# A change to a kernel

A Trainium2 kernel in Tile for eight cores. Each change is traced through the code before it is run; then its result is given, and at the end why.

## The inputs

From the reference program:

~~~python
kernel_name = 'mk_macaron_d1_jaxref_r8_5e8370'
_drawn_inputs = setup_float32
def setup_float32(seed: int=0):
    np.random.seed(seed)
    _w = jnp.asarray
    def _L0_attn_setup():
        import jax, jax.numpy as jnp
        import numpy as np
        B, T, D, H = (4, 256, 128, 16)
        E = D // H
        DH = D // 4
        key = jax.random.key(0)
        ks = jax.random.split(key, 9)
        s = D ** (-0.5)
        return {'x': jax.random.normal(ks[0], (B, T, D), jnp.float32), 'q_w': jax.random.normal(ks[1], (D, D), jnp.float32) * s, 'k_w': jax.random.normal(ks[2], (D, D), jnp.float32) * s, 'v_w': jax.random.normal(ks[3], (D, D), jnp.float32) * s, 'o_w': jax.random.normal(ks[4], (D, D), jnp.float32) * s, 'cs_w1': jax.random.normal(ks[5], (DH, D), jnp.float32) * s, 'cs_b1': jnp.zeros((DH,), jnp.float32), 'cs_w2': jax.random.normal(ks[6], (H, DH), jnp.float32) * DH ** (-0.5), 'cs_b2': jnp.zeros((H,), jnp.float32), 'decay_params': jax.random.normal(ks[7], (H, E), jnp.float32) + 3.0}
    _L0_attn_in = _L0_attn_setup()
    def _L0_ffn_setup():
        import jax, jax.numpy as jnp
        import numpy as np
        def _binarize(w):
            alpha = jax.lax.stop_gradient(jnp.mean(jnp.abs(w), axis=1, keepdims=True))
            bw = alpha * jnp.sign(w)
            return w + jax.lax.stop_gradient(bw - w)
        key = jax.random.key(0)
        k1, k2, k3, k4, k5 = jax.random.split(key, 5)
        D, H = (128, 512)
        x = jax.random.normal(k1, (64, 196, D), dtype=jnp.float32)
        w1 = jax.random.normal(k2, (H, D), dtype=jnp.float32) * 0.02
        b1 = jax.random.normal(k3, (H,), dtype=jnp.float32) * 0.02
        w2 = jax.random.normal(k4, (D, H), dtype=jnp.float32) * 0.02
        b2 = jax.random.normal(k5, (D,), dtype=jnp.float32) * 0.02
        return {'x': x, 'w1': w1, 'b1': b1, 'w2': w2, 'b2': b2}
    _L0_ffn_in = _L0_ffn_setup()
    _d = {'L0_attn_x': _L0_attn_in['x'], 'L0_attn_q_w': _L0_attn_in['q_w'], 'L0_attn_k_w': _L0_attn_in['k_w'], 'L0_attn_v_w': _L0_attn_in['v_w'], 'L0_attn_o_w': _L0_attn_in['o_w'], 'L0_attn_cs_w1': _L0_attn_in['cs_w1'], 'L0_attn_cs_b1': _L0_attn_in['cs_b1'], 'L0_attn_cs_w2': _L0_attn_in['cs_w2'], 'L0_attn_cs_b2': _L0_attn_in['cs_b2'], 'L0_attn_decay_params': _L0_attn_in['decay_params'], 'L0_ffn_w1': _L0_ffn_in['w1'], 'L0_ffn_b1': _L0_ffn_in['b1'], 'L0_ffn_w2': _L0_ffn_in['w2'], 'L0_ffn_b2': _L0_ffn_in['b2']}
    _x0 = _d['L0_attn_x']
    _d['L0_attn_x'] = jax.random.normal(jax.random.fold_in(jax.random.key(0), 1), (32, 256, 128), dtype=_x0.dtype)
    del _x0
    return _d
def setup_float32(seed=0):
    import zlib
    import numpy as np
    out = dict(_drawn_inputs(seed))
    spreads = {'L0_attn_cs_b1': (0.0, 0.419), 'L0_attn_cs_b2': (0.0, 0.1)}
    factors = {'L0_ffn_b1': 8.0, 'L0_ffn_b2': 4.233}
    for name, (base, spread) in spreads.items():
        noise = np.random.default_rng([zlib.crc32(name.encode()), seed]).standard_normal(out[name].shape)
        drawn = base * np.exp(spread * noise) if base else spread * noise
        out[name] = jnp.asarray(drawn.astype(out[name].dtype))
    for name, factor in factors.items():
        out[name] = (out[name] * factor).astype(out[name].dtype)
    return out
def setup_inputs():
    return {k: jnp.asarray(v).astype(jnp.bfloat16) for k, v in setup_float32(0).items()}
~~~

## The kernel

This version passes the check below.

~~~python
from concourse import bass, mybir
from concourse.libnrt import (
    CoreAddress,
    get_dma_mask_from_physical,
    logical_to_physical_core_id,
)
BF = mybir.dt.bfloat16
F32 = mybir.dt.float32
AF = mybir.ActivationFunctionType
OP = mybir.AluOpType
AX = mybir.AxisListType
ENG = mybir.EngineType
EPS = 1e-5
NB = 4
C = 128
D = 128
def input_shard_spec():
    return {"L0_attn_x": (("core_a", "core_b", "hbm"), None, None)}
def kernel(tc, ins, outs):
    nc = tc.nc
    ins = {n: a[:] if not isinstance(a, bass.AP) else a for n, a in ins.items()}
    x, out = ins["L0_attn_x"], outs[0]
    out = out if isinstance(out, bass.AP) else out[:]
    qw, kw, vw, ow = (ins[f"L0_attn_{n}_w"] for n in "qkvo")
    V, S, G, T = nc.vector, nc.scalar, nc.gpsimd, nc.tensor
    mm = T.matmul
    groups = [list(range(8))]
    def bc(ap, n, axis=1):
        shape = list(ap.shape)
        return ap.unsqueeze(axis).to_broadcast(shape[:axis] + [n] + shape[axis:])
    with (
        tc.sbuf_pool(name="const", bufs=1) as cp,
        tc.sbuf_pool(name="work", bufs=2) as wp,
        tc.psum_pool(name="big", bufs=2) as pb,
        tc.psum_pool(name="small", bufs=4) as ps,
        tc.tile_pool(name="dram", bufs=4, space=bass.MemoryType.DRAM) as dp,
    ):
        every = cp.tile([128, NB, 8, 2 * D], BF, name="every")
        with tc.collective(replica_groups=groups, shared_outs=[every[:]], sems=NB) as cc:
            xs = cp.tile([128, NB, 2, D], BF, name="xs")
            xv = x.rearrange("b (c r) d -> c b r d", r=2)
            w1s = cp.tile([128, 4, D], BF, name="w1s")
            w2s = cp.tile([128, 512], BF, name="w2s")
            aw = cp.tile([128, 4, D], BF, name="aw")
            c1 = cp.tile([32, D], BF, name="c1")
            c2 = cp.tile([16, 32], BF, name="c2")
            b1r = cp.tile([1, 512], BF, name="b1r")
            b2c = cp.tile([128, 1], BF, name="b2c")
            cb1 = cp.tile([32, 1], BF, name="cb1")
            cb2 = cp.tile([128, 1], BF, name="cb2")
            dec = cp.tile([128, 1], BF, name="dec")
            nc.sync.dma_start(out=xs[:, 0], in_=xv[:, 0])
            nc.scalar.dma_start(out=w1s[:], in_=ins["L0_ffn_w1"].rearrange("(p j) d -> p j d", j=4))
            nc.sync.dma_start(out=w2s[:], in_=ins["L0_ffn_w2"])
            nc.sync.dma_start(out=xs[:, 1:], in_=xv[:, 1:])
            nc.scalar.dma_start(out=b1r[:], in_=ins["L0_ffn_b1"].unsqueeze(0))
            nc.sync.dma_start(out=aw[:, 0], in_=qw)
            nc.scalar.dma_start(out=aw[:, 1], in_=kw)
            nc.sync.dma_start(out=aw[:, 2], in_=vw)
            nc.scalar.dma_start(out=b2c[:], in_=ins["L0_ffn_b2"].unsqueeze(1))
            nc.sync.dma_start(out=aw[:, 3], in_=ow)
            nc.sync.dma_start(out=c1[:], in_=ins["L0_attn_cs_w1"])
            nc.sync.dma_start(out=c2[:], in_=ins["L0_attn_cs_w2"])
            nc.sync.dma_start(out=cb1[:], in_=ins["L0_attn_cs_b1"].unsqueeze(1))
            nc.sync.dma_start(out=cb2[:], in_=bc(ins["L0_attn_cs_b2"], 8).unsqueeze(2))
            nc.sync.dma_start(out=dec[:], in_=ins["L0_attn_decay_params"].rearrange("h (e o) -> (h e) o", o=1))
            idt = cp.tile([128, 128], BF, name="idt")
            G.memset(idt[:], 0.0)
            G.affine_select(out=idt[:], in_=idt[:], compare_op=OP.not_equal, fill=1.0, base=0,
                            pattern=[[-1, 128]], channel_multiplier=1)
            nhalf = cp.tile([128, 8], F32, name="nhalf")
            G.memset(nhalf[:], -0.5)
            ones = cp.tile([1, 256], BF, name="ones")
            V.memset(ones[:], 1.0)
            beta = cp.tile([128, 1], F32, name="beta")
            V.memset(beta[:], (EPS / D) ** 0.5)
            cen = cp.tile([128, D + 1], BF, name="cen")
            V.tensor_scalar(cen[:, :D], idt[:], 1.0 / D, None, OP.subtract)
            V.memset(cen[:, D:], 1.0 / D)
            L2s, qEs, PEs = [], [], []
            for b in range(NB):
                L2 = cp.tile([128, C], F32, name=f"L2_{b}")
                qE = cp.tile([128, C], BF, name=f"qE_{b}")
                G.memset(L2[:, 0:1], 0.0)
                G.memset(qE[:, C - 1:], 0.0)
                L2s.append(L2)
                qEs.append(qE)
            for b in range(2):
                P_E = cp.tile([128, 8, C + 2], BF, name=f"PE_{b}")
                G.memset(P_E[:, :, 0:2], 0.0)
                PEs.append(P_E)
            a1 = cp.tile([128, 4], F32, name="a1")
            V.tensor_reduce(a1[:], w1s[:], AX.X, OP.add, apply_absolute_value=True)
            sg1 = cp.tile([128, 4, D], BF, name="sg1")
            S.sign(sg1[:], w1s[:])
            for j in range(4):
                V.tensor_scalar(sg1[:, j], sg1[:, j], a1[:, j:j + 1], 1.0 / D, OP.mult, OP.mult)
            W1T = cp.tile([128, 4, 128], BF, name="W1T")
            p = ps.tile([128, 512], F32, tag="sm", name="p")
            for j in range(4):
                mm(p[:, j * 128:(j + 1) * 128], sg1[:, j], idt[:], start=True, stop=True)
            S.copy(W1T[:].rearrange("p j h -> p (j h)"), p[:])
            a2 = cp.tile([128, 1], F32, name="a2")
            V.tensor_reduce(a2[:], w2s[:], AX.X, OP.add, apply_absolute_value=True)
            sg2 = cp.tile([128, 512], BF, name="sg2")
            S.sign(sg2[:], w2s[:])
            V.tensor_scalar(sg2[:], sg2[:], a2[:], 0.5 / 512, OP.mult, OP.mult)
            sg2v = sg2[:].rearrange("d (p j) -> d j p", j=4)
            W2A = cp.tile([128, 4, 130], BF, name="W2A")
            W2F = cp.tile([128, 4, 128], BF, name="W2F")
            for i in range(2):
                p = ps.tile([128, 512], F32, tag="sm", name="p")
                pv = p[:, :260].rearrange("p (j n) -> p j n", j=2)
                for j in range(2):
                    mm(pv[:, j, :129], sg2v[:, 2 * i + j], cen[:], start=True, stop=True)
                V.tensor_copy(W2A[:, 2 * i:2 * i + 2, :129], pv[:, :, :129])
            p = ps.tile([128, 512], F32, tag="sm", name="p")
            for j in range(4):
                mm(p[:, j * 128:(j + 1) * 128], sg2v[:, j], idt[:], start=True, stop=True)
            V.tensor_copy(W2F[:].rearrange("p j h -> p (j h)"), p[:])
            b2h = cp.tile([128, 1], BF, name="b2h")
            V.tensor_scalar(b2h[:], b2c[:], 0.5, None, OP.mult)
            b2A = cp.tile([1, 260], BF, name="b2A")
            p = ps.tile([128, 512], F32, tag="sm", name="p")
            mm(p[0:1, :129], b2h[:], cen[:], start=True, stop=True)
            mm(p[0:1, 130:258], b2h[:], idt[:], start=True, stop=True)
            V.tensor_copy(b2A[:, :129], p[0:1, :129])
            V.tensor_copy(b2A[:, 130:258], p[0:1, 130:258])
            b2F = b2A[:, 130:258]
            WT = cp.tile([128, 416], BF, name="WT")
            p = ps.tile([128, 512], F32, tag="sm", name="p")
            for j in range(3):
                mm(p[:, j * 128:(j + 1) * 128], aw[:, j], idt[:], start=True, stop=True)
            mm(p[:, 384:416], c1[:], idt[0:32, 0:32], start=True, stop=True)
            V.tensor_copy(WT[:], p[:, :416])
            c2T = cp.tile([32, 128], BF, name="c2T")
            BO = cp.tile([128, 128], BF, name="BO")
            E16 = cp.tile([16, 16, 8], BF, name="E16")
            V.tensor_copy(E16[:], bc(idt[0:16, 0:16], 8, 2))
            E16f = E16[:].rearrange("k h e -> k (h e)")
            p = ps.tile([128, 512], F32, tag="sm", name="p")
            mm(p[0:32, 0:128], c2[:], E16f, start=True, stop=True)
            mm(p[:, 128:256], E16f, E16f, start=True, stop=True)
            V.tensor_copy(c2T[:], p[0:32, 0:128])
            V.tensor_copy(BO[:], p[:, 128:256])
            owr = cp.tile([128, 8, 16, 8], BF, name="owr")
            G.tensor_copy(owr[:].rearrange("d f h e -> d f h e"),
                          aw[:, 3].rearrange("d (h f) -> d f h", f=8).unsqueeze(3).to_broadcast([128, 8, 16, 8]))
            OWA = cp.tile([128, 9, 130], BF, name="OWA")
            for i in range(3):
                p = ps.tile([128, 512], F32, tag="sm", name="p")
                pv = p[:, :390].rearrange("p (j n) -> p j n", j=3)
                for j in range(3):
                    f = 3 * i + j
                    w = owr[:, f].rearrange("d h e -> d (h e)") if f < 8 else aw[:, 3]
                    mm(pv[:, j, :129], w, cen[:], start=True, stop=True)
                V.tensor_copy(OWA[:, 3 * i:3 * i + 3, :129], pv[:, :, :129])
            la = cp.tile([128, 1], F32, name="la")
            lb = cp.tile([128, 1], F32, name="lb")
            S.activation(la[:], dec[:], AF.Tanh, scale=0.5)
            V.tensor_scalar(lb[:], la[:], 0.55, 0.55, OP.mult, OP.add)
            V.tensor_scalar(la[:], la[:], 0.05, 0.05, OP.mult, OP.add)
            cb2h = cp.tile([128, 1], F32, name="cb2h")
            V.tensor_scalar(cb2h[:], cb2[:], 0.5, None, OP.mult)
            cb1f = cp.tile([32, 1], F32, name="cb1f")
            V.tensor_copy(cb1f[:], cb1[:])
            def to_T(xn):
                p = ps.tile([128, 512], F32, tag="sm", name="p")
                for r in range(2):
                    mm(p[:, r * C:(r + 1) * C], xn[:, r], idt[:], start=True, stop=True)
                xT = wp.tile([128, 2 * C], BF, name="xT", bufs=3)
                S.copy(xT[:], p[:, :2 * C])
                return xT
            def ffn_in(xT):
                h = pb.tile([128, 4, 2 * C], F32, tag="big", name="h")
                g = wp.tile([128, 4, 2 * C], BF, name="g", bufs=2)
                b1v = b1r[:].rearrange("o (p j) -> o j p", j=4)
                for j in range(4):
                    mm(h[:, j], b1v[:, j], ones[:], start=True, stop=False)
                    mm(h[:, j], W1T[:, j], xT[:], start=False, stop=True)
                for i in range(2):
                    S.activation(g[:, 2 * i:2 * i + 2], h[:, 2 * i:2 * i + 2], AF.Gelu)
                return g
            def norm(p):
                xa = wp.tile([128, 2, 130], BF, name="xa", bufs=4)
                S.copy(xa[:, :, :129], p[:, :, :129])
                var = wp.tile([128, 2], F32, name="var", bufs=4)
                for r in range(2):
                    j = wp.tile([128, D], BF, name="junk")
                    S.activation(j[:], p[:, r, :D], AF.Square, scale=D ** -0.5, bias=beta[:],
                                 accum_out=var[:, r:r + 1])
                rs = wp.tile([128, 2], F32, name="rs", bufs=4)
                G.tensor_tensor(rs[:], var[:], nhalf[:, 0:2], OP.pow)
                xn = wp.tile([128, 2, D], BF, name="xn", bufs=3)
                for r in range(2):
                    V.tensor_scalar(xn[:, r], xa[:, r, :D], rs[:, r:r + 1], None, OP.mult)
                return xa, xn
            def stage_a(b):
                st = wp.tile([128, 2, 6], F32, name="st")
                mv = wp.tile([128, 2, 2], F32, name="mv")
                for r in range(2):
                    V.bn_stats(st[:, r], xs[:, b, r])
                    V.bn_aggr(mv[:, r], st[:, r])
                ve = wp.tile([128, 2], F32, name="ve")
                V.tensor_scalar(ve[:], mv[:, :, 1], EPS, None, OP.add)
                rs = wp.tile([128, 2], F32, name="rs0")
                G.tensor_tensor(rs[:], ve[:], nhalf[:, 0:2], OP.pow)
                xa = wp.tile([128, 2, 130], BF, name="xa0", bufs=3)
                xn = wp.tile([128, 2, D], BF, name="xn0")
                V.tensor_copy(xa[:, :, D], mv[:, :, 0])
                for r in range(2):
                    V.tensor_scalar(xa[:, r, :D], xs[:, b, r], mv[:, r, 0:1], None, OP.subtract)
                    V.tensor_scalar(xn[:, r], xs[:, b, r], mv[:, r, 0:1], rs[:, r:r + 1], OP.subtract, OP.mult)
                g = ffn_in(to_T(xn))
                p = ps.tile([128, 512], F32, tag="sm", name="p")
                pv = p[:, :260].rearrange("p (r n) -> p r n", r=2)
                for r in range(2):
                    mm(pv[:, r, :129], ones[:, :C], b2A[:, :129], start=True, stop=False)
                    mm(pv[:, r, :129], idt[:], xa[:, r, :129], start=False, stop=False)
                    for j in range(4):
                        mm(pv[:, r, :129], g[:, j, r * C:(r + 1) * C], W2A[:, j, :129], start=False, stop=j == 3)
                return norm(pv)
            def stage_b(b, x1, xn):
                xT = to_T(xn)
                p2 = ps.tile([128, 512], F32, tag="sm", name="p")
                mm(p2[:, 0:256], WT[:, 256:384], xT[:], start=True, stop=True)
                mm(p2[0:32, 256:512], WT[:, 384:416], xT[:], start=True, stop=True)
                p1 = ps.tile([128, 512], F32, tag="sm", name="p")
                for j in range(2):
                    mm(p1[:, j * 256:(j + 1) * 256], WT[:, j * 128:(j + 1) * 128], xT[:], start=True, stop=True)
                v = wp.tile([128, 2, C], BF, name="v", bufs=3)
                S.copy(v[:].rearrange("p r c -> p (r c)"), p2[:, 0:256])
                vd = dp.tile([128, 256], BF, name="vd")
                nc.sync.dma_start(out=vd[:], in_=v[:].rearrange("p r c -> p (r c)"))
                vb = wp.tile([128, 8, 2, C], BF, name="vb")
                nc.sync.dma_start(out=vb[:].rearrange("p f r c -> p (f r c)"),
                                  in_=bc(vd[:].rearrange("(h f) t -> h (f t)", f=8), 8))
                th1 = wp.tile([32, 256], BF, name="th1")
                S.activation(th1[:], p2[0:32, 256:512], AF.Tanh, bias=cb1f[:])
                qk = wp.tile([128, 2, 2, C], BF, name="qk")
                S.copy(qk[:].rearrange("p a r c -> p (a r c)"), p1[:])
                p3 = ps.tile([128, 512], F32, tag="sm", name="p")
                mm(p3[:, 0:256], c2T[:], th1[:], start=True, stop=True)
                lam = wp.tile([128, 2, C], F32, name="lam")
                lamf = lam[:].rearrange("p r c -> p (r c)")
                S.activation(lamf, p3[:, 0:256], AF.Tanh, scale=0.5, bias=cb2h[:])
                G.tensor_scalar(lamf, lamf, la[:], lb[:], OP.mult, OP.add)
                G.tensor_scalar(lamf, lamf, 0.9995, 0.0, OP.min, OP.max)
                L2, qE = L2s[b], qEs[b]
                qkd = wp.tile([128, C], BF, name="qkd")
                V.tensor_tensor(qkd[:], qk[:, 0, 0], qk[:, 1, 0], OP.mult)
                V.tensor_tensor(L2[:, 1:], lam[:, 0, 1:], lam[:, 1, 1:], OP.mult)
                V.tensor_tensor(qE[:, :C - 1], qk[:, 0, 0, 1:], lam[:, 0, 1:], OP.mult)
                V.tensor_tensor(qk[:, 1, 0], qk[:, 1, 0], lam[:, 1], OP.mult)
                kv = wp.tile([128, 8, 2, C], BF, name="kv")
                kvf = kv[:].rearrange("p f r c -> p f (r c)")
                V.tensor_tensor(kvf, vb[:].rearrange("p f r c -> p f (r c)"),
                                bc(qk[:, 1].rearrange("p r c -> p (r c)"), 8), OP.mult)
                U = pb.tile([128, 8, C], F32, tag="big", name="U")
                for i in range(2):
                    for r in range(2):
                        mm(U[:, 4 * i:4 * i + 4], idt[:], kv[:, 4 * i:4 * i + 4, r], start=r == 0, stop=r == 1)
                St = wp.tile([128, 8, C], BF, name="St")
                L8 = wp.tile([128, 8, C], F32, name="L8")
                G.tensor_copy(L8[:], bc(L2[:], 8))
                fl = "p f c -> p (f c)"
                V.tensor_tensor_scan(St[:].rearrange(fl), L8[:].rearrange(fl), U[:].rearrange(fl), 0.0, OP.mult, OP.add)
                P_E = PEs[b % 2]
                P_O = wp.tile([128, 8, C], BF, name="P_O")
                V.tensor_tensor(P_E[:, :, 2:], St[:], bc(qE[:], 8), OP.mult)
                V.tensor_tensor(P_O[:], St[:], bc(qk[:, 0, 1], 8), OP.mult)
                p4 = ps.tile([128, 512], F32, tag="sm", name="p")
                mm(p4[:, :C], BO[:], qkd[:], start=True, stop=True)
                yd = wp.tile([128, C], BF, name="yd")
                V.tensor_tensor(yd[:], p4[:, :C], v[:, 0], OP.mult)
                p5 = ps.tile([128, 512], F32, tag="sm", name="p")
                pv = p5[:, :260].rearrange("p (r n) -> p r n", r=2)
                mm(pv[:, 0, :129], idt[:], x1[:, 0, :129], start=True, stop=False)
                mm(pv[:, 0, :129], yd[:], OWA[:, 8, :129], start=False, stop=False)
                for f in range(8):
                    mm(pv[:, 0, :129], P_E[:, f, 1:C + 1], OWA[:, f, :129], start=False, stop=f == 7)
                mm(pv[:, 1, :129], idt[:], x1[:, 1, :129], start=True, stop=False)
                for f in range(8):
                    mm(pv[:, 1, :129], P_O[:, f], OWA[:, f, :129], start=False, stop=f == 7)
                return norm(pv)
            def stage_c(b, x2, xn):
                xf = wp.tile([128, 2, D], BF, name="xf")
                for r in range(2):
                    mf = wp.tile([128, 1], F32, name="mf", bufs=4)
                    G.tensor_copy(mf[:], x2[:, r, D:D + 1])
                    G.tensor_scalar(xf[:, r], x2[:, r, :D], mf[:], 0.0, OP.add, OP.add)
                g = ffn_in(to_T(xn))
                p = ps.tile([128, 512], F32, tag="sm", name="p")
                for r in range(2):
                    o = p[:, r * D:(r + 1) * D]
                    mm(o, ones[:, :C], b2F, start=True, stop=False)
                    mm(o, idt[:], xf[:, r], start=False, stop=False)
                    for j in range(4):
                        mm(o, g[:, j, r * C:(r + 1) * C], W2F[:, j], start=False, stop=j == 3)
                ob = cp.tile([128, 2 * D], BF, name=f"ob{b}")
                S.copy(ob[:], p[:, :2 * D])
                return ob
            ov = out.rearrange("(k b) (c r) d -> b c k (r d)", b=NB, r=2)
            n_in = []
            s1, s2, obs = {}, {}, {}
            for t in range(NB + 2):
                if t < NB:
                    s1[t] = stage_a(t)
                if 0 <= t - 1 < NB:
                    s2[t - 1] = stage_b(t - 1, *s1[t - 1])
                if 0 <= t - 2 < NB:
                    b = t - 2
                    obs[b] = stage_c(b, *s2[b])
                    nc.sync.dma_start(out=ov[b, :, 0], in_=obs[b][:])
                    for arm in tc.SwitchCoreId([ENG.Pool], n=128):
                        rank = arm.logical % 8
                        if rank == 0:
                            continue
                        home = logical_to_physical_core_id(arm.logical - rank, arm.node_id_4)
                        to = CoreAddress.from_physical(home)
                        mask = get_dma_mask_from_physical(int(arm) % 128, home)
                        cc.remote_dma(every[:, b, rank], obs[b][:], remote_sem=cc.sems[b],
                                      pid=to.pnc, routing_id=to.rid, dma_engine_mask=mask)
            for arm in tc.SwitchCoreId([ENG.Pool, ENG.SP], n=128):
                if arm.logical % 8:
                    continue
                n = sum(
                    get_dma_mask_from_physical(
                        logical_to_physical_core_id(arm.logical + r, arm.node_id_4), int(arm) % 128
                    ).bit_count()
                    for r in range(1, 8)
                )
                cc.wait_entry_barrier(synchronizes=[])
                for b in range(NB):
                    cc.wait_inc(cc.sems[b], n, acquire=[every[:, b]])
                    nc.sync.dma_start(out=ov[b, :, 1:], in_=every[:, b, 1:])
~~~

## The check

Each version is built for the chip and then run in the instruction-level simulator with its race detector on. The run must end, and the outputs must be finite and agree with the reference within bounds. A version can fail by a data race, a semaphore race, a deadlock, NaN or inf, wrong values, a read of memory that it has not written, or a refusal by the build. The simulator fills memory that was never written with NaN and refuses most reads of bytes that still belong to an earlier tile. Tile gives a tile its slot at its first write; tiles of one tag take their slots in the order in which the code first writes them, while other ready work may be reordered; a deadlock over slots is found when the kernel is built.

## Change 1, to the kernel above

~~~diff
--- before.py
+++ after.py
@@ -31,12 +31,14 @@
     with (
         tc.sbuf_pool(name="const", bufs=1) as cp,
         tc.sbuf_pool(name="work", bufs=2) as wp,
-        tc.psum_pool(name="big", bufs=2) as pb,
-        tc.psum_pool(name="small", bufs=4) as ps,
+        tc.psum_pool(name="bank", bufs=8) as ps,
         tc.tile_pool(name="dram", bufs=4, space=bass.MemoryType.DRAM) as dp,
     ):
+        def bank():
+            return ps.tile([128, 512], F32, tag="bank", name="bank")
         every = cp.tile([128, NB, 8, 2 * D], BF, name="every")
         with tc.collective(replica_groups=groups, shared_outs=[every[:]], sems=NB) as cc:
+            S.preload_act_table(AF.Gelu)
             xs = cp.tile([128, NB, 2, D], BF, name="xs")
             xv = x.rearrange("b (c r) d -> c b r d", r=2)
             w1s = cp.tile([128, 4, D], BF, name="w1s")
@@ -44,39 +46,45 @@
             aw = cp.tile([128, 4, D], BF, name="aw")
             c1 = cp.tile([32, D], BF, name="c1")
             c2 = cp.tile([16, 32], BF, name="c2")
-            b1r = cp.tile([1, 512], BF, name="b1r")
+            b1p = cp.tile([128, 512], BF, name="b1p")
             b2c = cp.tile([128, 1], BF, name="b2c")
             cb1 = cp.tile([32, 1], BF, name="cb1")
             cb2 = cp.tile([128, 1], BF, name="cb2")
             dec = cp.tile([128, 1], BF, name="dec")
+            wu = cp.tile([128, 512], BF, name="wu")
+            V.memset(wu[:], 0.0)
+            V.memset(b1p[:], 0.0)
             nc.sync.dma_start(out=xs[:, 0], in_=xv[:, 0])
             nc.scalar.dma_start(out=w1s[:], in_=ins["L0_ffn_w1"].rearrange("(p j) d -> p j d", j=4))
             nc.sync.dma_start(out=w2s[:], in_=ins["L0_ffn_w2"])
+            nc.scalar.dma_start(out=aw[:, 2], in_=vw)
             nc.sync.dma_start(out=xs[:, 1:], in_=xv[:, 1:])
-            nc.scalar.dma_start(out=b1r[:], in_=ins["L0_ffn_b1"].unsqueeze(0))
+            nc.scalar.dma_start(out=b1p[0:1, :], in_=ins["L0_ffn_b1"].unsqueeze(0))
             nc.sync.dma_start(out=aw[:, 0], in_=qw)
-            nc.scalar.dma_start(out=aw[:, 1], in_=kw)
-            nc.sync.dma_start(out=aw[:, 2], in_=vw)
-            nc.scalar.dma_start(out=b2c[:], in_=ins["L0_ffn_b2"].unsqueeze(1))
-            nc.sync.dma_start(out=aw[:, 3], in_=ow)
-            nc.sync.dma_start(out=c1[:], in_=ins["L0_attn_cs_w1"])
-            nc.sync.dma_start(out=c2[:], in_=ins["L0_attn_cs_w2"])
-            nc.sync.dma_start(out=cb1[:], in_=ins["L0_attn_cs_b1"].unsqueeze(1))
-            nc.sync.dma_start(out=cb2[:], in_=bc(ins["L0_attn_cs_b2"], 8).unsqueeze(2))
-            nc.sync.dma_start(out=dec[:], in_=ins["L0_attn_decay_params"].rearrange("h (e o) -> (h e) o", o=1))
+            nc.sync.dma_start(out=aw[:, 1], in_=kw)
             idt = cp.tile([128, 128], BF, name="idt")
             G.memset(idt[:], 0.0)
             G.affine_select(out=idt[:], in_=idt[:], compare_op=OP.not_equal, fill=1.0, base=0,
                             pattern=[[-1, 128]], channel_multiplier=1)
-            nhalf = cp.tile([128, 8], F32, name="nhalf")
+            nhalf = cp.tile([128, 2], F32, name="nhalf")
             G.memset(nhalf[:], -0.5)
-            ones = cp.tile([1, 256], BF, name="ones")
+            G.dma_start(out=b2c[:], in_=ins["L0_ffn_b2"].unsqueeze(1))
+            G.dma_start(out=c1[:], in_=ins["L0_attn_cs_w1"])
+            G.dma_start(out=c2[:], in_=ins["L0_attn_cs_w2"])
+            G.dma_start(out=cb1[:], in_=ins["L0_attn_cs_b1"].unsqueeze(1))
+            G.dma_start(out=cb2[:], in_=bc(ins["L0_attn_cs_b2"], 8).unsqueeze(2))
+            G.dma_start(out=dec[:], in_=ins["L0_attn_decay_params"].rearrange("h (e o) -> (h e) o", o=1))
+            G.dma_start(out=aw[:, 3], in_=ow)
+            p = bank()
+            for i in range(10):
+                mm(p[:], wu[:, 0:128], wu[:], start=True, stop=True)
+            ones = cp.tile([128, 256], BF, name="ones")
             V.memset(ones[:], 1.0)
             beta = cp.tile([128, 1], F32, name="beta")
             V.memset(beta[:], (EPS / D) ** 0.5)
             cen = cp.tile([128, D + 1], BF, name="cen")
+            V.memset(cen[:, D:], 1.0 / D)
             V.tensor_scalar(cen[:, :D], idt[:], 1.0 / D, None, OP.subtract)
-            V.memset(cen[:, D:], 1.0 / D)
             L2s, qEs, PEs = [], [], []
             for b in range(NB):
                 L2 = cp.tile([128, C], F32, name=f"L2_{b}")
@@ -89,97 +97,109 @@
                 P_E = cp.tile([128, 8, C + 2], BF, name=f"PE_{b}")
                 G.memset(P_E[:, :, 0:2], 0.0)
                 PEs.append(P_E)
-            a1 = cp.tile([128, 4], F32, name="a1")
-            V.tensor_reduce(a1[:], w1s[:], AX.X, OP.add, apply_absolute_value=True)
-            sg1 = cp.tile([128, 4, D], BF, name="sg1")
-            S.sign(sg1[:], w1s[:])
-            for j in range(4):
-                V.tensor_scalar(sg1[:, j], sg1[:, j], a1[:, j:j + 1], 1.0 / D, OP.mult, OP.mult)
+            b2A = cp.tile([128, 130], BF, name="b2A")
+            b2F = cp.tile([128, 128], BF, name="b2F")
+            V.memset(b2A[:], 0.0)
+            V.memset(b2F[:], 0.0)
             W1T = cp.tile([128, 4, 128], BF, name="W1T")
-            p = ps.tile([128, 512], F32, tag="sm", name="p")
-            for j in range(4):
-                mm(p[:, j * 128:(j + 1) * 128], sg1[:, j], idt[:], start=True, stop=True)
-            S.copy(W1T[:].rearrange("p j h -> p (j h)"), p[:])
-            a2 = cp.tile([128, 1], F32, name="a2")
-            V.tensor_reduce(a2[:], w2s[:], AX.X, OP.add, apply_absolute_value=True)
-            sg2 = cp.tile([128, 512], BF, name="sg2")
-            S.sign(sg2[:], w2s[:])
-            V.tensor_scalar(sg2[:], sg2[:], a2[:], 0.5 / 512, OP.mult, OP.mult)
-            sg2v = sg2[:].rearrange("d (p j) -> d j p", j=4)
+            def setup_w1():
+                a1 = cp.tile([128, 4], F32, name="a1")
+                V.tensor_reduce(a1[:], w1s[:], AX.X, OP.add, apply_absolute_value=True)
+                sg1 = cp.tile([128, 4, D], BF, name="sg1")
+                S.sign(sg1[:], w1s[:])
+                for j in range(4):
+                    V.tensor_scalar(sg1[:, j], sg1[:, j], a1[:, j:j + 1], 1.0 / D, OP.mult, OP.mult)
+                p = bank()
+                for j in range(4):
+                    mm(p[:, j * 128:(j + 1) * 128], sg1[:, j], idt[:], start=True, stop=True)
+                S.copy(W1T[:].rearrange("p j h -> p (j h)"), p[:])
             W2A = cp.tile([128, 4, 130], BF, name="W2A")
             W2F = cp.tile([128, 4, 128], BF, name="W2F")
-            for i in range(2):
-                p = ps.tile([128, 512], F32, tag="sm", name="p")
-                pv = p[:, :260].rearrange("p (j n) -> p j n", j=2)
-                for j in range(2):
-                    mm(pv[:, j, :129], sg2v[:, 2 * i + j], cen[:], start=True, stop=True)
-                V.tensor_copy(W2A[:, 2 * i:2 * i + 2, :129], pv[:, :, :129])
-            p = ps.tile([128, 512], F32, tag="sm", name="p")
-            for j in range(4):
-                mm(p[:, j * 128:(j + 1) * 128], sg2v[:, j], idt[:], start=True, stop=True)
-            V.tensor_copy(W2F[:].rearrange("p j h -> p (j h)"), p[:])
+            sg2 = cp.tile([128, 512], BF, name="sg2")
+            sg2v = sg2[:].rearrange("d (p j) -> d j p", j=4)
             b2h = cp.tile([128, 1], BF, name="b2h")
-            V.tensor_scalar(b2h[:], b2c[:], 0.5, None, OP.mult)
-            b2A = cp.tile([1, 260], BF, name="b2A")
-            p = ps.tile([128, 512], F32, tag="sm", name="p")
-            mm(p[0:1, :129], b2h[:], cen[:], start=True, stop=True)
-            mm(p[0:1, 130:258], b2h[:], idt[:], start=True, stop=True)
-            V.tensor_copy(b2A[:, :129], p[0:1, :129])
-            V.tensor_copy(b2A[:, 130:258], p[0:1, 130:258])
-            b2F = b2A[:, 130:258]
+            def setup_w2():
+                a2 = cp.tile([128, 1], F32, name="a2")
+                V.tensor_reduce(a2[:], w2s[:], AX.X, OP.add, apply_absolute_value=True)
+                S.sign(sg2[:], w2s[:])
+                V.tensor_scalar(sg2[:], sg2[:], a2[:], 0.5 / 512, OP.mult, OP.mult)
+                for i in range(2):
+                    p = bank()
+                    pv = p[:, :260].rearrange("p (j n) -> p j n", j=2)
+                    for j in range(2):
+                        mm(pv[:, j, :129], sg2v[:, 2 * i + j], cen[:], start=True, stop=True)
+                    V.tensor_copy(W2A[:, 2 * i:2 * i + 2, :129], pv[:, :, :129])
+                V.tensor_scalar(b2h[:], b2c[:], 0.5, None, OP.mult)
+                p = bank()
+                mm(p[0:1, :129], b2h[:], cen[:], start=True, stop=True)
+                mm(p[0:1, 130:258], b2h[:], idt[:], start=True, stop=True)
+                V.tensor_copy(b2A[0:1, :129], p[0:1, :129])
+                V.tensor_copy(b2F[0:1, :], p[0:1, 130:258])
+            def setup_w2f():
+                p = bank()
+                for j in range(4):
+                    mm(p[:, j * 128:(j + 1) * 128], sg2v[:, j], idt[:], start=True, stop=True)
+                S.copy(W2F[:].rearrange("p j h -> p (j h)"), p[:])
             WT = cp.tile([128, 416], BF, name="WT")
-            p = ps.tile([128, 512], F32, tag="sm", name="p")
-            for j in range(3):
-                mm(p[:, j * 128:(j + 1) * 128], aw[:, j], idt[:], start=True, stop=True)
-            mm(p[:, 384:416], c1[:], idt[0:32, 0:32], start=True, stop=True)
-            V.tensor_copy(WT[:], p[:, :416])
             c2T = cp.tile([32, 128], BF, name="c2T")
             BO = cp.tile([128, 128], BF, name="BO")
             E16 = cp.tile([16, 16, 8], BF, name="E16")
-            V.tensor_copy(E16[:], bc(idt[0:16, 0:16], 8, 2))
-            E16f = E16[:].rearrange("k h e -> k (h e)")
-            p = ps.tile([128, 512], F32, tag="sm", name="p")
-            mm(p[0:32, 0:128], c2[:], E16f, start=True, stop=True)
-            mm(p[:, 128:256], E16f, E16f, start=True, stop=True)
-            V.tensor_copy(c2T[:], p[0:32, 0:128])
-            V.tensor_copy(BO[:], p[:, 128:256])
-            owr = cp.tile([128, 8, 16, 8], BF, name="owr")
-            G.tensor_copy(owr[:].rearrange("d f h e -> d f h e"),
-                          aw[:, 3].rearrange("d (h f) -> d f h", f=8).unsqueeze(3).to_broadcast([128, 8, 16, 8]))
-            OWA = cp.tile([128, 9, 130], BF, name="OWA")
-            for i in range(3):
-                p = ps.tile([128, 512], F32, tag="sm", name="p")
-                pv = p[:, :390].rearrange("p (j n) -> p j n", j=3)
-                for j in range(3):
-                    f = 3 * i + j
-                    w = owr[:, f].rearrange("d h e -> d (h e)") if f < 8 else aw[:, 3]
-                    mm(pv[:, j, :129], w, cen[:], start=True, stop=True)
-                V.tensor_copy(OWA[:, 3 * i:3 * i + 3, :129], pv[:, :, :129])
+            wvr = cp.tile([128, 8, 16, 8], BF, name="wvr")
             la = cp.tile([128, 1], F32, name="la")
             lb = cp.tile([128, 1], F32, name="lb")
-            S.activation(la[:], dec[:], AF.Tanh, scale=0.5)
-            V.tensor_scalar(lb[:], la[:], 0.55, 0.55, OP.mult, OP.add)
-            V.tensor_scalar(la[:], la[:], 0.05, 0.05, OP.mult, OP.add)
             cb2h = cp.tile([128, 1], F32, name="cb2h")
-            V.tensor_scalar(cb2h[:], cb2[:], 0.5, None, OP.mult)
             cb1f = cp.tile([32, 1], F32, name="cb1f")
-            V.tensor_copy(cb1f[:], cb1[:])
+            def setup_attn():
+                p = bank()
+                for j in range(3):
+                    mm(p[:, j * 128:(j + 1) * 128], aw[:, j], idt[:], start=True, stop=True)
+                mm(p[:, 384:416], c1[:], idt[0:32, 0:32], start=True, stop=True)
+                S.copy(WT[:], p[:, :416])
+                G.tensor_copy(wvr[:], WT[:, 256:384].rearrange("d (h f) -> d f h", f=8)
+                              .unsqueeze(3).to_broadcast([128, 8, 16, 8]))
+                V.tensor_copy(E16[:], bc(idt[0:16, 0:16], 8, 2))
+                E16f = E16[:].rearrange("k h e -> k (h e)")
+                p = bank()
+                mm(p[0:32, 0:128], c2[:], E16f, start=True, stop=True)
+                mm(p[:, 128:256], E16f, E16f, start=True, stop=True)
+                V.tensor_copy(c2T[:], p[0:32, 0:128])
+                V.tensor_copy(BO[:], p[:, 128:256])
+                S.activation(la[:], dec[:], AF.Tanh, scale=0.5)
+                V.tensor_scalar(lb[:], la[:], 0.55, 0.55, OP.mult, OP.add)
+                V.tensor_scalar(la[:], la[:], 0.05, 0.05, OP.mult, OP.add)
+                V.tensor_scalar(cb2h[:], cb2[:], 0.5, None, OP.mult)
+                V.tensor_copy(cb1f[:], cb1[:])
+            owr = cp.tile([128, 8, 16, 8], BF, name="owr")
+            OWA = cp.tile([128, 9, 130], BF, name="OWA")
+            def setup_ow():
+                G.tensor_copy(owr[:], aw[:, 3].rearrange("d (h f) -> d f h", f=8)
+                              .unsqueeze(3).to_broadcast([128, 8, 16, 8]))
+                for i in range(3):
+                    p = bank()
+                    pv = p[:, :390].rearrange("p (j n) -> p j n", j=3)
+                    for j in range(3):
+                        f = 3 * i + j
+                        w = owr[:, f].rearrange("d h e -> d (h e)") if f < 8 else aw[:, 3]
+                        mm(pv[:, j, :129], w, cen[:], start=True, stop=True)
+                    S.copy(OWA[:, 3 * i:3 * i + 3, :129], pv[:, :, :129])
             def to_T(xn):
-                p = ps.tile([128, 512], F32, tag="sm", name="p")
+                p = bank()
                 for r in range(2):
                     mm(p[:, r * C:(r + 1) * C], xn[:, r], idt[:], start=True, stop=True)
                 xT = wp.tile([128, 2 * C], BF, name="xT", bufs=3)
                 S.copy(xT[:], p[:, :2 * C])
                 return xT
+            b1v = b1p[:].rearrange("o (p j) -> o j p", j=4)
             def ffn_in(xT):
-                h = pb.tile([128, 4, 2 * C], F32, tag="big", name="h")
                 g = wp.tile([128, 4, 2 * C], BF, name="g", bufs=2)
-                b1v = b1r[:].rearrange("o (p j) -> o j p", j=4)
-                for j in range(4):
-                    mm(h[:, j], b1v[:, j], ones[:], start=True, stop=False)
-                    mm(h[:, j], W1T[:, j], xT[:], start=False, stop=True)
                 for i in range(2):
-                    S.activation(g[:, 2 * i:2 * i + 2], h[:, 2 * i:2 * i + 2], AF.Gelu)
+                    h = bank()
+                    for k in range(2):
+                        j = 2 * i + k
+                        hk = h[:, k * 256:(k + 1) * 256]
+                        mm(hk, b1v[:, j], ones[:], start=True, stop=False)
+                        mm(hk, W1T[:, j], xT[:], start=False, stop=True)
+                    S.activation(g[:, 2 * i:2 * i + 2].rearrange("p j t -> p (j t)"), h[:], AF.Gelu)
                 return g
             def norm(p):
                 xa = wp.tile([128, 2, 130], BF, name="xa", bufs=4)
@@ -190,29 +210,33 @@
                     S.activation(j[:], p[:, r, :D], AF.Square, scale=D ** -0.5, bias=beta[:],
                                  accum_out=var[:, r:r + 1])
                 rs = wp.tile([128, 2], F32, name="rs", bufs=4)
-                G.tensor_tensor(rs[:], var[:], nhalf[:, 0:2], OP.pow)
+                G.tensor_tensor(rs[:], var[:], nhalf[:], OP.pow)
                 xn = wp.tile([128, 2, D], BF, name="xn", bufs=3)
                 for r in range(2):
                     V.tensor_scalar(xn[:, r], xa[:, r, :D], rs[:, r:r + 1], None, OP.mult)
                 return xa, xn
-            def stage_a(b):
+            def stage_a0(b):
                 st = wp.tile([128, 2, 6], F32, name="st")
                 mv = wp.tile([128, 2, 2], F32, name="mv")
                 for r in range(2):
                     V.bn_stats(st[:, r], xs[:, b, r])
+                for r in range(2):
                     V.bn_aggr(mv[:, r], st[:, r])
                 ve = wp.tile([128, 2], F32, name="ve")
                 V.tensor_scalar(ve[:], mv[:, :, 1], EPS, None, OP.add)
                 rs = wp.tile([128, 2], F32, name="rs0")
-                G.tensor_tensor(rs[:], ve[:], nhalf[:, 0:2], OP.pow)
-                xa = wp.tile([128, 2, 130], BF, name="xa0", bufs=3)
-                xn = wp.tile([128, 2, D], BF, name="xn0")
+                G.tensor_tensor(rs[:], ve[:], nhalf[:], OP.pow)
+                xa = wp.tile([128, 2, 130], BF, name="xa0", bufs=4)
+                xn = wp.tile([128, 2, D], BF, name="xn0", bufs=4)
+                for r in range(2):
+                    V.tensor_scalar(xa[:, r, :D], xs[:, b, r], mv[:, r, 0:1], None, OP.subtract)
                 V.tensor_copy(xa[:, :, D], mv[:, :, 0])
                 for r in range(2):
-                    V.tensor_scalar(xa[:, r, :D], xs[:, b, r], mv[:, r, 0:1], None, OP.subtract)
-                    V.tensor_scalar(xn[:, r], xs[:, b, r], mv[:, r, 0:1], rs[:, r:r + 1], OP.subtract, OP.mult)
+                    V.tensor_scalar(xn[:, r], xa[:, r, :D], rs[:, r:r + 1], None, OP.mult)
+                return xa, xn
+            def stage_a(xa, xn):
                 g = ffn_in(to_T(xn))
-                p = ps.tile([128, 512], F32, tag="sm", name="p")
+                p = bank()
                 pv = p[:, :260].rearrange("p (r n) -> p r n", r=2)
                 for r in range(2):
                     mm(pv[:, r, :129], ones[:, :C], b2A[:, :129], start=True, stop=False)
@@ -222,58 +246,74 @@
                 return norm(pv)
             def stage_b(b, x1, xn):
                 xT = to_T(xn)
-                p2 = ps.tile([128, 512], F32, tag="sm", name="p")
+                p2 = bank()
+                mm(p2[0:32, 256:512], WT[:, 384:416], xT[:], start=True, stop=True)
                 mm(p2[:, 0:256], WT[:, 256:384], xT[:], start=True, stop=True)
-                mm(p2[0:32, 256:512], WT[:, 384:416], xT[:], start=True, stop=True)
-                p1 = ps.tile([128, 512], F32, tag="sm", name="p")
+                p1 = bank()
                 for j in range(2):
                     mm(p1[:, j * 256:(j + 1) * 256], WT[:, j * 128:(j + 1) * 128], xT[:], start=True, stop=True)
+                th1 = wp.tile([32, 256], BF, name="th1")
+                S.activation(th1[:], p2[0:32, 256:512], AF.Tanh, bias=cb1f[:])
                 v = wp.tile([128, 2, C], BF, name="v", bufs=3)
                 S.copy(v[:].rearrange("p r c -> p (r c)"), p2[:, 0:256])
-                vd = dp.tile([128, 256], BF, name="vd")
-                nc.sync.dma_start(out=vd[:], in_=v[:].rearrange("p r c -> p (r c)"))
-                vb = wp.tile([128, 8, 2, C], BF, name="vb")
-                nc.sync.dma_start(out=vb[:].rearrange("p f r c -> p (f r c)"),
-                                  in_=bc(vd[:].rearrange("(h f) t -> h (f t)", f=8), 8))
-                th1 = wp.tile([32, 256], BF, name="th1")
-                S.activation(th1[:], p2[0:32, 256:512], AF.Tanh, bias=cb1f[:])
+                by_dma = b > 0
+                if by_dma:
+                    vd = dp.tile([128, 256], BF, name="vd")
+                    nc.sync.dma_start(out=vd[:], in_=v[:].rearrange("p r c -> p (r c)"))
+                    vb = wp.tile([128, 8, 2 * C], BF, name="vb")
+                    nc.sync.dma_start(out=vb[:].rearrange("p f t -> p (f t)"),
+                                      in_=bc(vd[:].rearrange("(h f) t -> h (f t)", f=8), 8))
+                p3 = bank()
+                mm(p3[:, 0:256], c2T[:], th1[:], start=True, stop=True)
                 qk = wp.tile([128, 2, 2, C], BF, name="qk")
                 S.copy(qk[:].rearrange("p a r c -> p (a r c)"), p1[:])
-                p3 = ps.tile([128, 512], F32, tag="sm", name="p")
-                mm(p3[:, 0:256], c2T[:], th1[:], start=True, stop=True)
                 lam = wp.tile([128, 2, C], F32, name="lam")
                 lamf = lam[:].rearrange("p r c -> p (r c)")
                 S.activation(lamf, p3[:, 0:256], AF.Tanh, scale=0.5, bias=cb2h[:])
-                G.tensor_scalar(lamf, lamf, la[:], lb[:], OP.mult, OP.add)
-                G.tensor_scalar(lamf, lamf, 0.9995, 0.0, OP.min, OP.max)
+                V.tensor_scalar(lamf, lamf, la[:], lb[:], OP.mult, OP.add)
+                V.tensor_scalar(lamf, lamf, 0.9995, 0.0, OP.min, OP.max)
                 L2, qE = L2s[b], qEs[b]
+                V.tensor_tensor(L2[:, 1:], lam[:, 0, 1:], lam[:, 1, 1:], OP.mult)
+                L4 = wp.tile([128, 4, C], F32, name="L4")
+                G.tensor_copy(L4[:], bc(L2[:], 4))
                 qkd = wp.tile([128, C], BF, name="qkd")
-                V.tensor_tensor(qkd[:], qk[:, 0, 0], qk[:, 1, 0], OP.mult)
-                V.tensor_tensor(L2[:, 1:], lam[:, 0, 1:], lam[:, 1, 1:], OP.mult)
-                V.tensor_tensor(qE[:, :C - 1], qk[:, 0, 0, 1:], lam[:, 0, 1:], OP.mult)
-                V.tensor_tensor(qk[:, 1, 0], qk[:, 1, 0], lam[:, 1], OP.mult)
-                kv = wp.tile([128, 8, 2, C], BF, name="kv")
-                kvf = kv[:].rearrange("p f r c -> p f (r c)")
-                V.tensor_tensor(kvf, vb[:].rearrange("p f r c -> p f (r c)"),
-                                bc(qk[:, 1].rearrange("p r c -> p (r c)"), 8), OP.mult)
-                U = pb.tile([128, 8, C], F32, tag="big", name="U")
-                for i in range(2):
-                    for r in range(2):
-                        mm(U[:, 4 * i:4 * i + 4], idt[:], kv[:, 4 * i:4 * i + 4, r], start=r == 0, stop=r == 1)
-                St = wp.tile([128, 8, C], BF, name="St")
-                L8 = wp.tile([128, 8, C], F32, name="L8")
-                G.tensor_copy(L8[:], bc(L2[:], 8))
+                G.tensor_tensor(qkd[:], qk[:, 0, 0], qk[:, 1, 0], OP.mult)
+                kE = wp.tile([128, 2, C], BF, name="kE")
+                V.tensor_tensor(kE[:, 0], qk[:, 1, 0], lam[:, 1], OP.mult)
+                V.tensor_copy(kE[:, 1], qk[:, 1, 1])
+                G.tensor_tensor(qE[:, :C - 1], qk[:, 0, 0, 1:], lam[:, 0, 1:], OP.mult)
+                kEf = kE[:].rearrange("p r c -> p (r c)")
                 fl = "p f c -> p (f c)"
-                V.tensor_tensor_scan(St[:].rearrange(fl), L8[:].rearrange(fl), U[:].rearrange(fl), 0.0, OP.mult, OP.add)
                 P_E = PEs[b % 2]
                 P_O = wp.tile([128, 8, C], BF, name="P_O")
-                V.tensor_tensor(P_E[:, :, 2:], St[:], bc(qE[:], 8), OP.mult)
-                V.tensor_tensor(P_O[:], St[:], bc(qk[:, 0, 1], 8), OP.mult)
-                p4 = ps.tile([128, 512], F32, tag="sm", name="p")
+                for i in range(2):
+                    fs = slice(4 * i, 4 * i + 4)
+                    kv = wp.tile([128, 4, 2, C], BF, name="kv", bufs=3)
+                    kvf = kv[:].rearrange("p f r c -> p f (r c)")
+                    if by_dma:
+                        V.tensor_tensor(kvf, vb[:, fs], bc(kEf, 4), OP.mult)
+                    else:
+                        for m in range(2):
+                            pb = bank()
+                            for k in range(2):
+                                mm(pb[:, k * 256:(k + 1) * 256],
+                                   wvr[:, 4 * i + 2 * m + k].rearrange("d h e -> d (h e)"), xT[:],
+                                   start=True, stop=True)
+                            V.tensor_tensor(kvf[:, 2 * m:2 * m + 2], pb[:].rearrange("p (f t) -> p f t", f=2),
+                                            bc(kEf, 2), OP.mult)
+                    U = bank()
+                    Uv = U[:].rearrange("p (f c) -> p f c", f=4)
+                    for r in range(2):
+                        mm(Uv, idt[:], kv[:, :, r], start=r == 0, stop=r == 1)
+                    St = wp.tile([128, 4, C], BF, name="St")
+                    V.tensor_tensor_scan(St[:].rearrange(fl), L4[:].rearrange(fl), U[:], 0.0, OP.mult, OP.add)
+                    V.tensor_tensor(P_E[:, fs, 2:], St[:], bc(qE[:], 4), OP.mult)
+                    V.tensor_tensor(P_O[:, fs], St[:], bc(qk[:, 0, 1], 4), OP.mult)
+                p4 = bank()
                 mm(p4[:, :C], BO[:], qkd[:], start=True, stop=True)
                 yd = wp.tile([128, C], BF, name="yd")
                 V.tensor_tensor(yd[:], p4[:, :C], v[:, 0], OP.mult)
-                p5 = ps.tile([128, 512], F32, tag="sm", name="p")
+                p5 = bank()
                 pv = p5[:, :260].rearrange("p (r n) -> p r n", r=2)
                 mm(pv[:, 0, :129], idt[:], x1[:, 0, :129], start=True, stop=False)
                 mm(pv[:, 0, :129], yd[:], OWA[:, 8, :129], start=False, stop=False)
@@ -286,14 +326,12 @@
             def stage_c(b, x2, xn):
                 xf = wp.tile([128, 2, D], BF, name="xf")
                 for r in range(2):
-                    mf = wp.tile([128, 1], F32, name="mf", bufs=4)
-                    G.tensor_copy(mf[:], x2[:, r, D:D + 1])
-                    G.tensor_scalar(xf[:, r], x2[:, r, :D], mf[:], 0.0, OP.add, OP.add)
+                    G.tensor_scalar(xf[:, r], x2[:, r, :D], x2[:, r, D:D + 1], 1.0, OP.add, OP.mult)
                 g = ffn_in(to_T(xn))
-                p = ps.tile([128, 512], F32, tag="sm", name="p")
+                p = bank()
                 for r in range(2):
                     o = p[:, r * D:(r + 1) * D]
-                    mm(o, ones[:, :C], b2F, start=True, stop=False)
+                    mm(o, ones[:, :C], b2F[:], start=True, stop=False)
                     mm(o, idt[:], xf[:, r], start=False, stop=False)
                     for j in range(4):
                         mm(o, g[:, j, r * C:(r + 1) * C], W2F[:, j], start=False, stop=j == 3)
@@ -301,26 +339,35 @@
                 S.copy(ob[:], p[:, :2 * D])
                 return ob
             ov = out.rearrange("(k b) (c r) d -> b c k (r d)", b=NB, r=2)
-            n_in = []
-            s1, s2, obs = {}, {}, {}
-            for t in range(NB + 2):
+            s0, s1, s2, obs = {}, {}, {}, {}
+            s0[0] = stage_a0(0)
+            setup_w1()
+            setup_w2()
+            s1[0] = stage_a(*s0[0])
+            setup_attn()
+            s0[1] = stage_a0(1)
+            s1[1] = stage_a(*s0[1])
+            s2[0] = stage_b(0, *s1[0])
+            setup_ow()
+            setup_w2f()
+            for t in range(2, NB + 2):
                 if t < NB:
-                    s1[t] = stage_a(t)
-                if 0 <= t - 1 < NB:
+                    s0[t] = stage_a0(t)
+                    s1[t] = stage_a(*s0[t])
+                if t - 1 < NB:
                     s2[t - 1] = stage_b(t - 1, *s1[t - 1])
-                if 0 <= t - 2 < NB:
-                    b = t - 2
-                    obs[b] = stage_c(b, *s2[b])
-                    nc.sync.dma_start(out=ov[b, :, 0], in_=obs[b][:])
-                    for arm in tc.SwitchCoreId([ENG.Pool], n=128):
-                        rank = arm.logical % 8
-                        if rank == 0:
-                            continue
-                        home = logical_to_physical_core_id(arm.logical - rank, arm.node_id_4)
-                        to = CoreAddress.from_physical(home)
-                        mask = get_dma_mask_from_physical(int(arm) % 128, home)
-                        cc.remote_dma(every[:, b, rank], obs[b][:], remote_sem=cc.sems[b],
-                                      pid=to.pnc, routing_id=to.rid, dma_engine_mask=mask)
+                b = t - 2
+                obs[b] = stage_c(b, *s2[b])
+                nc.sync.dma_start(out=ov[b, :, 0], in_=obs[b][:])
+                for arm in tc.SwitchCoreId([ENG.Pool], n=128):
+                    rank = arm.logical % 8
+                    if rank == 0:
+                        continue
+                    home = logical_to_physical_core_id(arm.logical - rank, arm.node_id_4)
+                    to = CoreAddress.from_physical(home)
+                    mask = get_dma_mask_from_physical(int(arm) % 128, home)
+                    cc.remote_dma(every[:, b, rank], obs[b][:], remote_sem=cc.sems[b],
+                                  pid=to.pnc, routing_id=to.rid, dma_engine_mask=mask)
             for arm in tc.SwitchCoreId([ENG.Pool, ENG.SP], n=128):
                 if arm.logical % 8:
                     continue
~~~

### Trace

1. The diff in order.
 - Pools: `big` (2 × 4 KiB) and `small` (4 × 2 KiB) become one `bank` pool, 8 × 2 KiB.
 - `S.preload_act_table(AF.Gelu)` is added.
 - `b1r` becomes `b1p` [128,512]; `wu` is new; loads move among SP, ACT and Pool queues.
 - Ten warm-up matmuls go into one bank; `ones` grows to 128 rows.
 - `b2A`, `b2F` become 128-row tiles; the weight setup is split into `setup_w1`, `setup_w2`, `setup_w2f`, `setup_attn`, `setup_ow`; `wvr` is new.
 - `ffn_in` uses two `h` banks; `stage_a` splits off `stage_a0`.
 - `stage_b`: batch 0 gets v by matmul through `wvr`; the scan runs in two halves; `kE` and `L4` are new.
 - `stage_c`: `mf` is dropped. The main loop is peeled, with explicit setup calls.

2. PSUM space. `ps.tile([128, 512], F32, tag="bank")` is 512 × 4 = 2048 bytes, one bank; eight make 16 KiB, the whole partition, and no other PSUM pool remains. It fits.

3. Zero-padded operands. `V.memset(b1p[:], 0.0)` precedes the row-0 DMA, so Tile orders them as a write after a write. `mm(hk, b1v[:, j], ones[:], ...)` contracts 128 rows: row 0 gives b1 × 1, rows 1 to 127 give 0 × 1. `b2A` is cleared over all 130 columns, then row 0 gets 0:129; `b2F` row 0 gets 128 values. The sums equal the old one-row products. `wu` is cleared before the warm-up matmuls, and their bank is never read.

4. Does a second `start=True` harm a sum in the `h` bank? For k=0, columns 0:256 get a start and then an accumulate, closed. For k=1 the start clears the bits of the whole bank, but not its data, as the Trainium skill's PSUM page states; the k=0 sum is already complete. The same holds in `p2`, whose two products are single matmuls. ACT's read of `p2[0:32, 256:512]` against PE's write of `p2[:, 0:256]` lies in one tile, and same-tensor bank accesses of two engines are serialised.

5. The `wvr` path for b=0. `wvr[d,f,h,e]` = `WT[d, 256+8h+f]`; the matmul with lhsT `wvr[:, f]` puts v channel 8h+f on partition (h,e). The old broadcast of `vd` gave the same. For i=0, m=0, k=0 the index is f=0; for i=1, m=1, k=1 it is 4+2+1 = 7. `pb` viewed as [128,2,256] meets `kvf[:, 2m:2m+2]` [128,2,256], with one PSUM input on VectorE. The algebra holds.

6. Scan halves. `L4` is [128,4,128], and `L2[:,0]` is 0, so the state resets at every f; starting half two from 0.0 loses nothing. `U` is 4 × 128 = 512 columns. `kE[:,0]` = k0·lam1 and `kE[:,1]` = k1, as before; `qkd` reads an unmodified `qk[:,1,0]`. Good.

7. Rotating slots. `xa` has 4 slots, written in order a0, a1, b0, a2, b1, a3, b2, b3. The fifth (b1) takes the slot of a0, last read in `stage_b(0)`; the sixth and seventh (a3, b2) can take those of a1 and b0, read in `stage_b(1)` and in `stage_c(0)` at t=2. `xn` has 3: the fourth (a2) follows the read in `stage_b(0)`, the sixth (a3) follows `stage_c(0)`. No cycle there.

8. Writers of each setup tile against the new call order. The calls run:
 - `stage_a0(0)`, `setup_w1()`, `setup_w2()`, `stage_a(*s0[0])`: reads `W1T`, `W2A`, `b2A`, all written by then.
 - `setup_attn()`: writes `WT`, `wvr`, `E16`, `c2T`, `BO`, `la`, `lb`, `cb2h`, `cb1f`.
 - `stage_a0(1)`, `stage_a(*s0[1])`.
 - `s2[0] = stage_b(0, *s1[0])`.
 - `setup_ow()`, then `setup_w2f()`.
 `W2F` is read first in `stage_c(0)` at t=2, after its writer.

9. Does `stage_b(0)` need anything that `setup_ow` writes? Its tail holds `mm(pv[:, 0, :129], yd[:], OWA[:, 8, :129], ...)` and eight matmuls per half on `OWA[:, f, :129]`. The only write of that name is `S.copy(OWA[:, 3 * i:3 * i + 3, :129], pv[:, :, :129])` inside `setup_ow`. `OWA = cp.tile(...)` merely declares it, with no memset. Defining `setup_ow` earlier executes nothing; it is called only after `stage_b(0)` has been traced.

10. Could scheduling save it? Tile derives dependencies from the access history in trace order. At `stage_b(0)` the history of `OWA` has no write, so the 17 matmuls have no producer to wait for. The later copies become writes after those reads, so they are held behind them and cannot move ahead. The order is fixed the wrong way. The tile has also had no first write, hence no slot, at that read. Batch 0 thus reads never-written bytes on every schedule. Batches 1 to 3 come after `setup_ow` and are sound.

11. Remaining places. `G.tensor_scalar(xf[:, r], x2[:, r, :D], x2[:, r, D:D+1], 1.0, OP.add, OP.mult)` passes a bf16 pointer scalar on Pool; the Trainium skill's scalar-operand rule is written for VectorE and does not settle Pool. Arithmetically (x + mean) × 1 is right. The Pool loads of `c1`, `cb2` and the rest keep shapes and precede their readers in trace order. The remote part is only re-indented.

12. Weighing. The certain fault is the read of `OWA` in `stage_b(0)` ahead of `setup_ow()`. It is met before any output forms; NaN would only be its sequel, and a refusal over the absent slot is a lesser possibility, as is one over the bf16 scalar. The forecast is a read of unwritten memory.

Verdict before the run: it reads memory that it has not written, or goes out of bounds (chance of passing: 4 in 100).

### Result

The version read memory that it had not written, or went out of bounds.

~~~text
concourse.bass_interp.WorkerFailure: Worker process crashed during simulation: 1 (exit code 1), 2 (exit code 1), 3 (exit code 1), 4 (exit code 1), 5 (exit code 1), 6 (exit code 1), 7 (exit code 1), 8 (exit code 1)
Worker 1 raised RuntimeError: Attempt to read data for sbuf tensor OWA_203 (id: 51) accessed memory that's uninitialized
(The other workers' errors are in this exception's `raised`, and on stderr.)
~~~

## Trying a fix

Steps 9 and 10 found this fault. The message's `OWA_203` is the tile `OWA`, which `stage_b(0)` reads before `setup_ow()` writes it. The simulator calls it uninitialized, and all of workers 1 to 8 crashed. The writer has to be called before that first reader.

~~~diff
--- before.py
+++ after.py
@@ -348,6 +348,6 @@
             s0[1] = stage_a0(1)
             s1[1] = stage_a(*s0[1])
+            setup_ow()
             s2[0] = stage_b(0, *s1[0])
-            setup_ow()
             setup_w2f()
             for t in range(2, NB + 2):
~~~

The three copies into `OWA` now precede all its reads in trace order, so each matmul waits for its copy. `setup_ow()` needs only `aw[:, 3]` and `cen`, both written earlier, and its three banks come from the same eight slots without a cycle. `W2F` is already written before `stage_c(0)`. What remains is a fault the crash hid, most likely in `stage_c`, where Pool takes a bf16 scalar; the build accepted it, so a pass is likely. Chance of passing: 86 in 100.

The patched version passed the check.

The pass confirms that moving `setup_ow()` ahead of `stage_b(0)` cures the fault, and it bears out the forecast that the Pool scalar in `stage_c` would be accepted; the patched version was not run on a chip. The patch gives up one part of the reordering: `setup_ow` is no longer traced behind batch 0's `stage_b`, though it still follows `stage_a` of batches 0 and 1. The check calls for no other mend.

## Why change 1 failed

The deciding rule is that a read must follow a write of the same bytes in code order, because Tile takes dependencies from the accesses in that order. That such a read fails comes from the check's stated terms and the message; how Tile orders it comes from its dependency tracking, as step 10 says. Before the change the block that fills `OWA` stood inline, ahead of every stage.

A chip would be harmed: the code makes batch 0 multiply by whatever bytes lie there, so its outputs would be wrong (not run).

The trace in hindsight. The forecast was right, and steps 9 and 10 decided it. The count of 17 matmuls holds: 9 for half 0 and 8 for half 1. The order of writes in step 7 holds too.

The result settles step 12's doubt over a missing slot: the build went through and the simulator objected. The bf16 scalar on Pool, left open in step 11, stays in the patched version, which passed, so the check accepts it.

To carry over. When inline setup is split into functions and called between stages, list for each constant tile the writes that fill it and check that the calls making them precede the first call that reads those bytes, be it a stage or another setup function, the tail of that call included.
